# Regrouping the score matmuls of the decay attention into pairs of head groups, and reordering the tensor and vector engines' steps around them

A Trainium2 kernel in raw Bass, reviewed for correctness before it was run.

## The reference

~~~python
import numpy as np
import jax
import jax.numpy as jnp
def _softmax(x, axis=-1):
    return jax.nn.softmax(x, axis=axis)
def _gelu(x):
    return jax.nn.gelu(x, approximate=True)
def _silu(x):
    return jax.nn.silu(x)
def _sigmoid(x):
    return jax.nn.sigmoid(x)
def _layernorm(x, axis=-1, eps=1e-05):
    m = jnp.mean(x, axis=axis, keepdims=True)
    v = jnp.var(x, axis=axis, keepdims=True)
    return (x - m) / jnp.sqrt(v + eps)
def _scatter_add(tgt, idx, src, axis=0):
    return tgt.at[idx].add(src)
def _segment_sum(src, seg, n):
    return jax.ops.segment_sum(src, seg, n)
kernel_name = 'mk_hybrid_d1_jaxref_r8_4f3e2b'
def setup_inputs(seed: int=0):
    np.random.seed(seed)
    _w = jnp.asarray
    def _L0_attn_a_setup():
        import jax, jax.numpy as jnp
        import numpy as np
        import math
        N_EMBD = 128
        N_HEAD = 16
        HEAD_SIZE = N_EMBD // N_HEAD
        LAYER_IDX = 2
        LAMBDA_INIT = 0.8 - 0.6 * math.exp(-0.3 * (LAYER_IDX - 1))
        LN_EPS = 1e-05
        B, T = (4, 128)
        key = jax.random.key(seed)
        ks = jax.random.split(key, 11)
        s = 0.02
        return {'x': jax.random.normal(ks[0], (B, T, N_EMBD), dtype=jnp.float32), 'Wq1': jax.random.normal(ks[1], (N_EMBD, N_EMBD), dtype=jnp.float32) * s, 'Wq2': jax.random.normal(ks[2], (N_EMBD, N_EMBD), dtype=jnp.float32) * s, 'Wk1': jax.random.normal(ks[3], (N_EMBD, N_EMBD), dtype=jnp.float32) * s, 'Wk2': jax.random.normal(ks[4], (N_EMBD, N_EMBD), dtype=jnp.float32) * s, 'Wv': jax.random.normal(ks[5], (N_EMBD, 2 * N_EMBD), dtype=jnp.float32) * s, 'Wc': jax.random.normal(ks[6], (2 * N_EMBD, N_EMBD), dtype=jnp.float32) * s, 'lq1': jax.random.normal(ks[7], (N_HEAD, HEAD_SIZE), dtype=jnp.float32) * 0.1, 'lk1': jax.random.normal(ks[8], (N_HEAD, HEAD_SIZE), dtype=jnp.float32) * 0.1, 'lq2': jax.random.normal(ks[9], (N_HEAD, HEAD_SIZE), dtype=jnp.float32) * 0.1, 'lk2': jax.random.normal(ks[10], (N_HEAD, HEAD_SIZE), dtype=jnp.float32) * 0.1}
    _L0_attn_a_in = _L0_attn_a_setup()
    def _L0_attn_b_setup():
        import jax, jax.numpy as jnp
        import numpy as np
        B, N, D = (2, 1024, 128)
        H, Dh = (16, 64)
        P = H * Dh
        EPS = 1e-06
        DECAY_BIAS_SHIFT = 2.0
        def _elu_plus_one(x):
            return jax.nn.elu(x) + 1.0
        def _ssd_scan(q, k, v, a, eps):
            qT = jnp.moveaxis(q, 2, 0)
            kT = jnp.moveaxis(k, 2, 0)
            vT = jnp.moveaxis(v, 2, 0)
            aT = jnp.moveaxis(a, 2, 0)
            Bb, Hh, _, Dk = q.shape
            Dv = v.shape[-1]
            S0 = jnp.zeros((Bb, Hh, Dk, Dv), q.dtype)
            z0 = jnp.zeros((Bb, Hh, Dk), q.dtype)
            def step(carry, inp):
                S, z = carry
                qt, kt, vt, at = inp
                S = at[..., None, None] * S + kt[..., :, None] * vt[..., None, :]
                z = at[..., None] * z + kt
                num = jnp.einsum('bhk,bhkv->bhv', qt, S)
                den = jnp.einsum('bhk,bhk->bh', qt, z) + eps
                return ((S, z), num / den[..., None])
            _, outT = jax.lax.scan(step, (S0, z0), (qT, kT, vT, aT))
            return jnp.moveaxis(outT, 0, 2)
        key = jax.random.key(seed)
        ks = jax.random.split(key, 7)
        s_in = 1.0 / np.sqrt(D)
        s_out = 1.0 / np.sqrt(P)
        return {'x': jax.random.normal(ks[0], (B, N, D), jnp.float32), 'Wq': jax.random.normal(ks[1], (D, P), jnp.float32) * s_in, 'Wk': jax.random.normal(ks[2], (D, P), jnp.float32) * s_in, 'Wv': jax.random.normal(ks[3], (D, P), jnp.float32) * s_in, 'Wo': jax.random.normal(ks[4], (P, D), jnp.float32) * s_out, 'Wa': jax.random.normal(ks[5], (D, H), jnp.float32) * s_in, 'ba': jnp.zeros((H,), jnp.float32)}
    _L0_attn_b_in = _L0_attn_b_setup()
    def _L0_ffn_setup():
        import jax, jax.numpy as jnp
        import numpy as np
        D_MODEL = 128
        D_FF = 512
        N_EXPERTS = 8
        TOP_K = 2
        B, T = (4, 256)
        key = jax.random.key(seed)
        ks = jax.random.split(key, 5)
        x = jax.random.normal(ks[0], (B, T, D_MODEL), dtype=jnp.float32)
        def lin(k, shape, fan_in):
            return jax.random.normal(k, shape, dtype=jnp.float32) / np.float32(np.sqrt(fan_in))
        return {'x': x, 'router_w': lin(ks[1], (N_EXPERTS, D_MODEL), D_MODEL), 'w_gate': lin(ks[2], (N_EXPERTS, D_MODEL, D_FF), D_MODEL), 'w_up': lin(ks[3], (N_EXPERTS, D_MODEL, D_FF), D_MODEL), 'w_down': lin(ks[4], (N_EXPERTS, D_FF, D_MODEL), D_FF)}
    _L0_ffn_in = _L0_ffn_setup()
    _d = {'L0_attn_a_x': _L0_attn_a_in['x'], 'L0_attn_a_Wq1': _L0_attn_a_in['Wq1'], 'L0_attn_a_Wq2': _L0_attn_a_in['Wq2'], 'L0_attn_a_Wk1': _L0_attn_a_in['Wk1'], 'L0_attn_a_Wk2': _L0_attn_a_in['Wk2'], 'L0_attn_a_Wv': _L0_attn_a_in['Wv'], 'L0_attn_a_Wc': _L0_attn_a_in['Wc'], 'L0_attn_a_lq1': _L0_attn_a_in['lq1'], 'L0_attn_a_lk1': _L0_attn_a_in['lk1'], 'L0_attn_a_lq2': _L0_attn_a_in['lq2'], 'L0_attn_a_lk2': _L0_attn_a_in['lk2'], 'L0_attn_b_Wq': _L0_attn_b_in['Wq'], 'L0_attn_b_Wk': _L0_attn_b_in['Wk'], 'L0_attn_b_Wv': _L0_attn_b_in['Wv'], 'L0_attn_b_Wo': _L0_attn_b_in['Wo'], 'L0_attn_b_Wa': _L0_attn_b_in['Wa'], 'L0_attn_b_ba': _L0_attn_b_in['ba'], 'L0_ffn_router_w': _L0_ffn_in['router_w'], 'L0_ffn_w_gate': _L0_ffn_in['w_gate'], 'L0_ffn_w_up': _L0_ffn_in['w_up'], 'L0_ffn_w_down': _L0_ffn_in['w_down']}
    _x0 = _d['L0_attn_a_x']
    _d['L0_attn_a_x'] = jax.random.normal(jax.random.fold_in(jax.random.key(seed), 1), (2, 1024, 128), dtype=_x0.dtype)
    del _x0
    return _d
def reference(L0_attn_a_x, L0_attn_a_Wq1, L0_attn_a_Wq2, L0_attn_a_Wk1, L0_attn_a_Wk2, L0_attn_a_Wv, L0_attn_a_Wc, L0_attn_a_lq1, L0_attn_a_lk1, L0_attn_a_lq2, L0_attn_a_lk2, L0_attn_b_Wq, L0_attn_b_Wk, L0_attn_b_Wv, L0_attn_b_Wo, L0_attn_b_Wa, L0_attn_b_ba, L0_ffn_router_w, L0_ffn_w_gate, L0_ffn_w_up, L0_ffn_w_down):
    def _L0_attn_a_ref(x, Wq1, Wq2, Wk1, Wk2, Wv, Wc, lq1, lk1, lq2, lk2):
        import jax, jax.numpy as jnp
        import numpy as np
        import math
        N_EMBD = 128
        N_HEAD = 16
        HEAD_SIZE = N_EMBD // N_HEAD
        LAYER_IDX = 2
        LAMBDA_INIT = 0.8 - 0.6 * math.exp(-0.3 * (LAYER_IDX - 1))
        LN_EPS = 1e-05
        B, T = (4, 128)
        Bx, Tx, C = x.shape
        H, hs = (N_HEAD, HEAD_SIZE)
        scale = 1.0 / math.sqrt(hs)
        q1 = (x @ Wq1).reshape(Bx, Tx, H, hs)
        q2 = (x @ Wq2).reshape(Bx, Tx, H, hs)
        k1 = (x @ Wk1).reshape(Bx, Tx, H, hs)
        k2 = (x @ Wk2).reshape(Bx, Tx, H, hs)
        v = (x @ Wv).reshape(Bx, Tx, H, 2 * hs)
        att1 = jnp.einsum('bqhd,bkhd->bhqk', q1, k1) * scale
        att2 = jnp.einsum('bqhd,bkhd->bhqk', q2, k2) * scale
        causal = jnp.tril(jnp.ones((Tx, Tx), dtype=bool))
        neg_inf = jnp.float32(-jnp.inf)
        att1 = jnp.where(causal, att1, neg_inf)
        att2 = jnp.where(causal, att2, neg_inf)
        a1 = jax.nn.softmax(att1, axis=-1)
        a2 = jax.nn.softmax(att2, axis=-1)
        lam1 = jnp.exp(jnp.sum(lq1 * lk1, axis=-1))
        lam2 = jnp.exp(jnp.sum(lq2 * lk2, axis=-1))
        lam_full = lam1 - lam2 + LAMBDA_INIT
        att = a1 - lam_full[None, :, None, None] * a2
        y = jnp.einsum('bhqk,bkhd->bqhd', att, v)
        mu = jnp.mean(y, axis=-1, keepdims=True)
        var = jnp.mean(jnp.square(y - mu), axis=-1, keepdims=True)
        y = (y - mu) / jnp.sqrt(var + LN_EPS)
        y = y * (1.0 - LAMBDA_INIT)
        y = y.reshape(Bx, Tx, 2 * C)
        return y @ Wc
    def _L0_attn_b_ref(x, Wq, Wk, Wv, Wo, Wa, ba):
        import jax, jax.numpy as jnp
        import numpy as np
        B, N, D = (2, 1024, 128)
        H, Dh = (16, 64)
        P = H * Dh
        EPS = 1e-06
        DECAY_BIAS_SHIFT = 2.0
        def _elu_plus_one(x):
            return jax.nn.elu(x) + 1.0
        def _ssd_scan(q, k, v, a, eps):
            qT = jnp.moveaxis(q, 2, 0)
            kT = jnp.moveaxis(k, 2, 0)
            vT = jnp.moveaxis(v, 2, 0)
            aT = jnp.moveaxis(a, 2, 0)
            Bb, Hh, _, Dk = q.shape
            Dv = v.shape[-1]
            S0 = jnp.zeros((Bb, Hh, Dk, Dv), q.dtype)
            z0 = jnp.zeros((Bb, Hh, Dk), q.dtype)
            def step(carry, inp):
                S, z = carry
                qt, kt, vt, at = inp
                S = at[..., None, None] * S + kt[..., :, None] * vt[..., None, :]
                z = at[..., None] * z + kt
                num = jnp.einsum('bhk,bhkv->bhv', qt, S)
                den = jnp.einsum('bhk,bhk->bh', qt, z) + eps
                return ((S, z), num / den[..., None])
            _, outT = jax.lax.scan(step, (S0, z0), (qT, kT, vT, aT))
            return jnp.moveaxis(outT, 0, 2)
        b, n, _ = x.shape
        q = (x @ Wq).reshape(b, n, H, Dh).transpose(0, 2, 1, 3)
        k = (x @ Wk).reshape(b, n, H, Dh).transpose(0, 2, 1, 3)
        v = (x @ Wv).reshape(b, n, H, Dh).transpose(0, 2, 1, 3)
        q = _elu_plus_one(q)
        k = _elu_plus_one(k)
        a = jax.nn.sigmoid(x @ Wa + ba + DECAY_BIAS_SHIFT)
        a = a.transpose(0, 2, 1)
        out = _ssd_scan(q, k, v, a, EPS)
        out = out.transpose(0, 2, 1, 3).reshape(b, n, P)
        return out @ Wo
    def _L0_ffn_ref(x, router_w, w_gate, w_up, w_down):
        import jax, jax.numpy as jnp
        import numpy as np
        D_MODEL = 128
        D_FF = 512
        N_EXPERTS = 8
        TOP_K = 2
        B, T = (4, 256)
        Bx, Tx, D = x.shape
        xf = x.reshape(-1, D)
        logits = xf @ router_w.T
        scores = jax.nn.softmax(logits, axis=-1)
        topk_scores, topk_ids = jax.lax.top_k(scores, TOP_K)
        topk_scores = topk_scores / topk_scores.sum(-1, keepdims=True)
        cw = (jax.nn.one_hot(topk_ids, N_EXPERTS, dtype=xf.dtype) * topk_scores[..., None]).sum(1)
        def body(acc, inputs):
            wg, wu, wd, w = inputs
            h = jax.nn.silu(xf @ wg) * (xf @ wu)
            acc = acc + w[:, None] * (h @ wd)
            return (acc, None)
        out, _ = jax.lax.scan(body, jnp.zeros_like(xf), (w_gate, w_up, w_down, cw.T))
        return out.reshape(Bx, Tx, D)
    x = L0_attn_a_x
    x = x + _L0_attn_a_ref(_layernorm(x, axis=-1), L0_attn_a_Wq1, L0_attn_a_Wq2, L0_attn_a_Wk1, L0_attn_a_Wk2, L0_attn_a_Wv, L0_attn_a_Wc, L0_attn_a_lq1, L0_attn_a_lk1, L0_attn_a_lq2, L0_attn_a_lk2)
    x = x + _L0_ffn_ref(_layernorm(x, axis=-1), L0_ffn_router_w, L0_ffn_w_gate, L0_ffn_w_up, L0_ffn_w_down)
    x = x + _L0_attn_b_ref(_layernorm(x, axis=-1), L0_attn_b_Wq, L0_attn_b_Wk, L0_attn_b_Wv, L0_attn_b_Wo, L0_attn_b_Wa, L0_attn_b_ba)
    x = x + _L0_ffn_ref(_layernorm(x, axis=-1), L0_ffn_router_w, L0_ffn_w_gate, L0_ffn_w_up, L0_ffn_w_down)
    return x
_drawn_inputs = setup_inputs
def setup_inputs(seed=0):
    import zlib
    import numpy as np
    out = dict(_drawn_inputs(seed))
    spreads = {'L0_attn_b_ba': (0.0, 0.283)}
    factors = {'L0_attn_a_lq1': 3.468, 'L0_attn_a_lk1': 3.611}
    for name, (base, spread) in spreads.items():
        noise = np.random.default_rng([zlib.crc32(name.encode()), seed]).standard_normal(out[name].shape)
        drawn = base * np.exp(spread * noise) if base else spread * noise
        out[name] = jnp.asarray(drawn.astype(out[name].dtype))
    for name, factor in factors.items():
        out[name] = (out[name] * factor).astype(out[name].dtype)
    return out
~~~

## The kernel before

This version passed the check below.

Parts that the change does not touch are left out, as marked.

~~~python
import math
from contextlib import ExitStack
import concourse.bass as bass
from concourse import mybir
F32 = mybir.dt.float32
BF16 = mybir.dt.bfloat16
U32 = mybir.dt.uint32
ALU = mybir.AluOpType
ACT = mybir.ActivationFunctionType
AX = mybir.AxisListType
P = 128
LAMBDA_INIT = 0.8 - 0.6 * math.exp(-0.3 * (2 - 1))
LN_EPS = 1e-5
NEG = -1e30
FIXED_COLUMNS = 128
MAXIMA_DONE = 0.90
TWO_BF16_ONES = 0x3F803F80
class Chain:
    def __init__(self, eng, sem, base=0):
        self.eng, self.sem, self.n, self.base = eng, sem, 0, base
    def link(self, ins):
        self.n += 1
        ins.then_inc(self.sem, 1)
        self.eng.wait_ge(self.sem, self.base + self.n)
def from_(t, lo):
    return not isinstance(t, int) or t >= lo
def over_pairs(eng, lo, hi, body, width=2):
# ... lines 28 to 37 left out
def mark_experts(nc, chain, route, first, n):
    E = Router.E
# ... lines 40 to 47 left out
def diff_attention(nc, X, W3, ident, identb, io, router_w, scratch, norm, route, load_next):
    NB, NTOK, D, H, HS = 2, 1024, 128, 16, 8
    NT = NB * NTOK // P
    KB = NTOK // P
    G = NB * H // 2
    U = 4
    VW = 32
    PARTS = ((0, 0), (0, 1), (0, 2), (1, 0), (1, 1), (2, 0))
    KR = 8 * len(PARTS)
    KM = KR + 2
    HALF = (0, 64)
    SC = 1.0 / math.sqrt(HS)
    QK = scratch["qk"]
    E = Router.E
    with ExitStack() as ctx:
        def sb(name, shape, dt=F32):
            return ctx.enter_context(nc.sbuf_tensor(name, shape, dt))
        def sem(name):
            return nc.alloc_semaphore(name)
        NQ = 3
        half = NQ * 2 * NTOK // 2
        VP = sb("VP", [P, G, KB, 2, VW])
        OT = sb("OT", [P, G, NTOK])
        maskb, maskx = (sb(n, [P, 4, P], BF16) for n in ("maskb", "maskx"))
        identx = sb("identx", [P, P], BF16)
        turned_over = nc.alloc_semaphore("a_turned_over")
        QS, KS = (W3[:, i * half:(i + 1) * half].bitcast(BF16).rearrange("p (s h n) -> p s h n", s=NQ, h=2)
                  for i in range(2))
        g_loaded = [nc.alloc_semaphore(f"g_loaded{i}") for i in range(NQ)]
        parts_stored = [nc.alloc_semaphore(f"a_parts_stored{b}") for b in range(NB)]
        NLOAD = 16 * 2 * (len(PARTS) + 3)
        NSTORED = 16 * 3 * 4
# ... lines 80 to 88 left out
        NPT = 16
# ... lines 90 to 92 left out
        XNT, W, WVC = behind[:, 0:NTOK * NB], behind[:, 2048:2560].rearrange("p (i n) -> p i n", i=4), behind[:, 2560:2816]
        WCX = sb("WCX", [P, 2, P + E])
# ... lines 95 to 105 left out
        with ExitStack() as c2:
            def sb2(name, shape, dt=F32):
                return c2.enter_context(nc.sbuf_tensor("a_" + name, shape, dt))
            def s2(name):
                return nc.alloc_semaphore("a_" + name)
            BT = NT // NB
# ... lines 112 to 116 left out
            WR = sb2("WR", [P, 2, 2, 2, 64])
# ... lines 118 to 121 left out
            tp = c2.enter_context(nc.psum_tensor("a_tp", [P, 2, 512], F32))
            pp = c2.enter_context(nc.psum_tensor("a_pp", [P, 3, 512], F32))
            pv = c2.enter_context(nc.psum_tensor("a_pv", [P, 2, 512], F32))
            lxp = c2.enter_context(nc.psum_tensor("a_lx", [P, 512], F32))
# ... lines 126 to 338 left out
        with ExitStack() as c2:
            def s2(name):
                return nc.alloc_semaphore(name)
            NPB = 16
            PB = c2.enter_context(nc.sbuf_tensor("PB", [P, NPB, 512], F32))
            mx = c2.enter_context(nc.sbuf_tensor("mx", [P, 2, 3, 2, 2, KB], F32))
            mxc = c2.enter_context(nc.sbuf_tensor("mxc", [P, 2 * 2 * KB], F32))
            mrow = c2.enter_context(nc.sbuf_tensor("mrow", [U * KB, 2, P], BF16))
            S1 = c2.enter_context(nc.psum_tensor("S1", [P, 2, 2, 512], F32))
            S2 = c2.enter_context(nc.psum_tensor("S2", [P, 3, 512], F32))
            PV = c2.enter_context(nc.psum_tensor("PV", [P, 512], F32))
            def sb2(name, shape, dt=F32):
                return c2.enter_context(nc.sbuf_tensor(name, shape, dt))
            NP = NT // 2
            EARLY = 12
# ... lines 354 to 360 left out
            TP = [S1[:, t].rearrange("p a f -> p (a f)") for t in range(2)]
            YT = [S2[:, b] for b in range(2)]
            OC = [S2[:, 2], PV[:]]
# ... lines 364 to 391 left out
            TURN_LAG = 1
# ... lines 393 to 403 left out
            VALUE_LAG = 2
# ... lines 405 to 420 left out
            LEAD = 6 * 1024
# ... lines 422 to 428 left out
            FIRST_TURN = slots_upto.index(len(slots))
            with nc.Block() as block:
# ... lines 431 to 462 left out
                def _(pe):
# ... lines 464 to 513 left out
                    def value_step(g, n, part):
# ... lines 515 to 539 left out
                        for m, (i, kb, shift, col, end) in enumerate(parts[part]):
                            last = m == len(parts[part]) - 1 and (part == 1 or not parts[1])
                            for u in range(U):
                                slot = ((g * N2 + i) * U + u) % NPB
                                ins = nc.tensor.matmul(PV[32 * u:32 * u + 32, shift + col:shift + end],
                                                       VP[:, g, kb, u // 2, :], PB[:, slot, col:end],
                                                       start=(kb == 0 and part == 0 and m == 0), stop=(last and n in (END0, N2 - 1)))
                        if parts[part] and (part == 1 or not parts[1]):
                            ins.then_inc(pv_done, 1)
                    def turn(t):
# ... lines 550 to 587 left out
                    def unit(u):
                        if u >= 3:
                            kind, n = units[u - 3]
                            if kind == "v":
                                pe.wait_ge(values_taken, n - N0 + 1)
                            elif n in by_dve:
                                pe.wait_ge(dve_rest, by_dve.index(n) + 1)
                            else:
# ... lines 596 to 607 left out
                    for n in range(slots_upto[0]):
                        max_slot(n)
                        while n < N1 and u < units_upto[n]:
                            unit(u)
                            u += 1
# ... lines 613 to 615 left out
                    for n in range(G * N2 + VALUE_LAG):
# ... lines 617 to 621 left out
                        for h in range(2):
                            if ahead:
                                max_slot(ahead.pop(0))
                            if n < G * N2:
                                score_pair(g, i, h)
                            if h and ahead:
                                max_slot(ahead.pop(0))
                            if n >= VALUE_LAG:
# ... lines 630 to 646 left out
                def _(act):
# ... lines 648 to 675 left out
                    for n in range(G * N2):
                        g, i = divmod(n, N2)
                        for u in range(U):
                            j = n * U + u
                            if u == U // 2:
                                if i == END0 + VALUE_LAG and g == G - 1:
                                    act.wait_ge(pv_done, g * N2 + END0 + 1)
                                    nc.scalar.activation(OT[:, g, 0:512], PV[:], ACT.Copy).then_inc(pv_free, 1)
                                if i == VALUE_LAG - 1 and g:
                                    second_sums(g - 1)
                            act.wait_ge(s2_done, j + 1)
                            if n == 2 and u == 0:
                                act.wait_ge(p2_ready, len(items))
                            if n >= 4 and u == 0:
                                act.wait_ge(pv_done, n - 3 + (1 if (n - 4) % N2 == 2 else 0))
                            nc.scalar.activation(PB[:, j % NPB, :], S2[:, j % 3, :], ACT.Exp, scale=SC).then_inc(exp_done, 1)
# ... lines 692 to 722 left out
                def _(pool):
# ... lines 724 to 744 left out
                    for g in range(G):
                        for i, k in masked:
                            n = g * N2 + i
                            pool.wait_ge(exp_done, (n + 1) * U)
                            first, col = n * U % NPB, t2[i][k][3]
                            tri = PB[:, first:first + U, col:col + P]
                            nc.gpsimd.affine_select(out=tri, in_=tri, compare_op=ALU.is_ge, fill=0.0, base=0,
                                                    pattern=[[0, U], [1, P]], channel_multiplier=-1).then_inc(mask_done, 1)
# ... lines 753 to 764 left out
                def _(dve):
                    nc.vector.memset(mx[:], NEG).then_inc(const_s, 1)
                    dve.wait_ge(const_s, 1)
                    def maximum(n):
                        _, g, i = slots[n]
                        b = n % 2
                        dve.wait_ge(s1_done, n + 1)
                        if i == 0 and g >= 2:
                            dve.wait_ge(m_part, g - 1)
                        if t1[i][0] == "diag":
# ... lines 775 to 815 left out
                    for n, (kind, g, i) in enumerate(slots):
# ... lines 817 to 822 left out
                        if 1 <= n <= N1:
                            for u in range(units_upto[n - 2] if n >= 2 else 0, units_upto[n - 1]):
                                if units[u][1] in by_dve and units[u][0] == "qk":
                                    remainder(units[u][1])
                        if n == N0:
# ... lines 828 to 910 left out
class Router:
    E, TOPK, FF = 8, 2, 512
    NT = 16
    SLOTS = NT * TOPK + E - 1
def load_experts(nc, sp, W3, io, loaded):
    E, FF = Router.E, Router.FF
# ... lines 917 to 922 left out
def moe(nc, tag, X, W3, ident, scratch, norm, route, statistics_done, deviations_done, experts_loaded, prefetch, store=None, follow=None):
    E, FF, NT, SLOTS = Router.E, Router.FF, Router.NT, Router.SLOTS
    FK = FF // P
    NTOK, ROWS = NT * P, 2 * NT * P
    NQ, TQ = 4, 4
    XD, YD = scratch["xn"], scratch["yd"]
    n = E * FF
    WD = W3[:, 2 * n:3 * n].rearrange("p (e k d) -> p e k d", e=E, d=P)
    XB, YB = 8, 4
    PC, PI = 4, 8
    with ExitStack() as ctx:
        def sb(name, shape, dt=F32):
            return ctx.enter_context(nc.sbuf_tensor(f"{tag}_{name}", shape, dt))
        def ps(name, shape):
            return ctx.enter_context(nc.psum_tensor(f"{tag}_{name}", shape, F32))
        def sems(names):
            return [nc.alloc_semaphore(f"{tag}_{name}") for name in names.split()]
        stats, mv, sd, rstd, shift = norm["stats"], norm["mv"], norm["sd"], sb("rstd", [P, NT]), sb("shift", [P, NT])
        XN = sb("XN", [P, NT, P])
# ... lines 942 to 961 left out
        GB = sb("GB", [P, NQ, 2, TQ, P])
        GP, UP = ps("GP", [P, 2, FF]), ps("UP", [P, 2, FF])
        XT, YP = (ps(k, [P, 512]) for k in ("XT", "YP"))
        RC, IV = UP[:, 0], UP[:, 1]
# ... lines 966 to 979 left out
        HE = 16 + E
        ZP = XT[:, 0:NT * HE]
        YTS = xs[:].rearrange("p b d -> p (b d)")
        NCONST = 8
        def quarter(q):
            return slice(TQ * q, TQ * q + TQ)
        def results_in(eng, k):
            for b in range(YB):
# ... lines 988 to 991 left out
        with nc.Block() as block:
# ... lines 993 to 1049 left out
            def _(pe):
# ... lines 1051 to 1059 left out
                for m, c in enumerate(order):
                    pe.wait_ge(placed, m + 1)
                    planes = 3 if c >= PC // 2 else 2
                    for i in range(PI):
                        last = nc.tensor.matmul(IV[:, 0:planes * SLOTS].rearrange("p (a s) -> p a s", a=planes),
                                                place_oh[:, c, :, i], marks[:, c, 0:planes, :, i],
                                                start=(m == 0 and i == 0), stop=(m == PC - 1 and i == PI - 1))
                last.then_inc(iv_done, 1)
                pe.wait_ge(experts_loaded, 48)
# ... lines 1069 to 1101 left out
                def output_weights():
                    WOX = follow["WOX"]
# ... lines 1104 to 1238 left out
            def _(dve):
# ... lines 1240 to 1268 left out
                chain.link(nc.vector.tensor_tensor(sel[:], pos[:].unsqueeze(1).to_broadcast([P, 2, NT, E]), OH[:], ALU.mult))
                with nc.allow_low_precision(reason="one place below 2^13 and zeros"):
                    chain.link(nc.vector.reduce_sum(posi[:], sel[:].rearrange("p k t e -> p (k t) e"), AX.X))
                nc.vector.tensor_scalar(sloti[:], posi[:], 7, None, ALU.logical_shift_right)
# ... lines 1273 to 1365 left out
def decay_attention(nc, X, ident, weights, LR, norm, route, XNT, zz, mz):
    NT, CPS, D, H, DH = 16, 8, 128, 16, 64
    HP, HG = H // 2, 4
    VW = DH + 1
    EPS = 1e-6
    with ExitStack() as ctx:
        def sb(name, shape, dt=F32):
            return ctx.enter_context(nc.sbuf_tensor("d_" + name, shape, dt))
        def sem(name):
            return nc.alloc_semaphore("d_" + name)
        WQ, WK, WV, WOX, w_loaded = weights
        E = Router.E
# ... lines 1378 to 1380 left out
        LTS = sb("LTS", [P, 2, P])
        LQ = sb("LQ", [P, 2, H, P])
# ... lines 1383 to 1385 left out
        S = sb("S", [P, HP, 2, VW])
# ... lines 1387 to 1391 left out
        QT = sb("QT", [P, 2, HP, P])
        KT = sb("KT", [P, 2, HP, P])
        KS = sb("KS", [P, 2, H * DH])
        SD = sb("SD", [P, HP, 2, VW])
        DM = sb("DM", [P, 4, 2, 2, P])
        WB = sb("WB", [P, 2, 2, 2, P])
        ox = sb("ox", [P, 4, VW])
        O = sb("O", [P, 2, H, VW])
# ... lines 1400 to 1402 left out
        YN = sb("YN", [P, H * DH])
        YTS = sb("YTS", [P, HP, P])
        def psum(name, shape):
            return ctx.enter_context(nc.psum_tensor("d_" + name, shape, F32))
        PA, AT = psum("PA", [P, 2, 512]), psum("AT", [P, 2, 512])
        OI, OX = psum("OI", [P, 512]), psum("OX", [P, 512])
        TR, SU = psum("TR", [P, 4, P]), psum("SU", [P, 512])
        names = ("xc_ready", "proj_done", "elu_done", "v_done", "exp_done", "yt_done", "yt_copied", "kt_done",
                 "kt_copied", "at_done", "expd_done", "neg_done", "w_done", "inter_done", "intra_done",
                 "ox_ready", "comb_done", "rd_step", "rd_ready", "yn_done", "wo_done", "x_added", "su_done", "ks_done",
                 "sd_done", "supd_done", "masked", "stats_done", "moments_done")
        (xc_ready, proj_done, elu_done, v_done, exp_done, yt_done, yt_copied, kt_done,
         kt_copied, at_done, expd_done, neg_done, w_done, inter_done, intra_done,
         ox_ready, comb_done, rd_step, rd_ready, yn_done, wo_done, x_added, su_done, ks_done,
         sd_done, supd_done, masked, stats_done, moments_done) = map(sem, names)
        LP, TP, LTP = OI, OX, AT[:, 0]
        LR0 = AT[:, 1]
        laB = etmp[:, 2].rearrange("p (h n) -> p h n", n=P)
        first_values = (SU[:], TR[:].rearrange("p j n -> p (j n)"))
# ... lines 1422 to 1435 left out
        with nc.Block() as block:
# ... lines 1437 to 1448 left out
            def _(pe):
# ... lines 1450 to 1452 left out
                def keys(n, b):
                    pe.wait_ge(xc_ready, n + 1)
                    for c in range(2):
                        if from_(n, 1):
                            pe.wait_ge(elu_done, n * 4 + (c - 1))
                        project_natural(b, c, WK, c)
                def values(n, b, c):
                    pe.wait_ge(elu_done, n * 4 + (c + 1))
                    project_natural(b, c, WV, c)
                def queries(n, b, c):
# ... lines 1463 to 1468 left out
                def keys_turn(n, b, c):
                    if c:
                        pe.wait_ge(kt_copied, n * 2 + 1)
                    else:
                        pe.wait_ge(elu_done, n * 4 + 2)
                        if from_(n, 2):
                            pe.wait_ge(yt_copied, (n - 1) * 2)
                        elif n == 1:
                            pe.wait_ge(v_done, 2)
                    for j in range(4):
# ... lines 1479 to 1481 left out
                def outputs_turn(t, c):
                    if c:
                        pe.wait_ge(yt_copied, t * 2 + 1)
                    else:
                        pe.wait_ge(yn_done, t + 1)
                        pe.wait_ge(kt_copied, t * 2 + 4 if not isinstance(t, int) or t < NT - 1 else 2 * NT)
                    for j in range(4):
                        hp = 4 * c + j
                        last = nc.tensor.transpose(TR[:, j], YN[:, hp * P:(hp + 1) * P], ident[:])
                    last.then_inc(yt_done, 1)
                def project_out(t, half_updates):
                    pe.wait_ge(yt_copied, t * 2 + 2)
                    pe.wait_ge(supd_done, half_updates)
                    for hp in range(HP):
                        last = nc.tensor.matmul(SU[:, 0:D + E], YTS[:, hp], WOX[:, hp], start=(hp == 0), stop=(hp == HP - 1))
                    last.then_inc(wo_done, 1)
                def scores(t, b, i):
                    if i or from_(t, 1):
                        pe.wait_ge(w_done, t * 4 + i)
                    if i % 2 == 0:
                        pe.wait_ge(kt_copied, t * 2 + (1 + i // 2))
                        pe.wait_ge(elu_done, t * 4 + (3 + i // 2))
                    for r in range(2):
                        for a in range(2):
                            q = slice(64 * a, 64 * a + 64)
                            last = nc.tensor.matmul(AT[:, a, r * P:(r + 1) * P], KT[q, b, 2 * i + r], QT[q, b, 2 * i + r],
                                                    start=True, stop=True)
                    last.then_inc(at_done, 1)
                def across_chunks(t, b, i):
                    if i or from_(t, 1):
                        pe.wait_ge(comb_done, t * 4 + i)
                    if from_(t, 1) and i % 2 == 0:
                        pe.wait_ge(supd_done, t * 2 + (i // 2 - 1))
                    for j in range(2):
                        hp = 2 * i + j
                        last = nc.tensor.matmul(OX[:, 2 * j * VW:2 * (j + 1) * VW], QT[:, b, hp, :],
                                                S[:, hp].rearrange("p h v -> p (h v)"), start=True, stop=True)
                    last.then_inc(inter_done, 1)
                def within_chunk(t, b, i):
                    pe.wait_ge(w_done, t * 4 + (i + 1))
                    for j in range(4):
                        h = 4 * i + j
                        for q0 in (0, 64):
                            last = nc.tensor.matmul(OI[q0:q0 + 64, j * VW:(j + 1) * VW],
                                                    WB[:, i % 2, j % 2, j // 2, q0:q0 + 64], V1[:, b, h, :],
                                                    start=True, stop=True)
                    last.then_inc(intra_done, 1)
                def state(t, b, c):
                    if c == 0:
                        pe.wait_ge(ks_done, t + 1)
                        if from_(t, 1):
                            pe.wait_ge(supd_done, t * 2)
                        else:
                            pe.wait_ge(v_done, 1)
                    elif from_(t, 1):
                        pe.wait_ge(x_added, t)
                    else:
                        pe.wait_ge(supd_done, 1)
                    for j in range(4):
                        for h in range(2):
                            hh = 2 * (4 * c + j) + h
                            last = nc.tensor.matmul(SU[64 * h:64 * h + 64, j * VW:(j + 1) * VW],
                                                    KS[:, b, hh * DH:(hh + 1) * DH], V1[:, b, hh, :],
                                                    start=True, stop=True)
                    last.then_inc(su_done, 1)
                def slot(t, b, i, last=False):
                    across_chunks(t, b, i)
                    if i < 3:
                        scores(t, b, i + 1)
                    elif not last:
                        scores(t + 1, 1 - b, 0)
                    within_chunk(t, b, i)
                def step(t, b, last=False):
                    first = isinstance(t, int) and t == 0
                    n, nb = t + 1, 1 - b
                    slot(t, b, 0)
                    if not first:
                        state(t - 1, nb, 1)
                    if not last:
                        keys(n, nb)
                    slot(t, b, 1)
                    state(t, b, 0)
                    for c in range(2):
                        if not last:
                            values(n, nb, c)
                        if not first:
                            outputs_turn(t - 1, c)
                    slot(t, b, 2)
                    for c in range(2):
                        if not last:
                            keys_turn(n, nb, c)
                            queries(n, nb, c)
                    slot(t, b, 3, last)
                    if not first:
                        project_out(t - 1, t * 2 + 1)
                def first_values_of(c):
                    nc.tensor.matmul(first_values[c], xc[:, 0], WV[:, c * 512:(c + 1) * 512], start=True, stop=True)\
# ... lines 1579 to 1604 left out
                nc.tensor.matmul(TP[:, 0:NT * H], ones[:], laf, start=True, stop=True).then_inc(l_done, 1)
                pe.wait_ge(kt_copied, 2)
                first_values_of(1)
                pe.wait_ge(lt_copied, 1)
                pe.wait_ge(expd_done, 1)
                scores(0, 0, 0)
                pe.wait_ge(e_ready, 4)
                step(0, 0)
# ... lines 1613 to 1623 left out
            def _(act):
                def exp_(n, k, j, done=None):
                    act.wait_ge(proj_done, n * 6 + (j + 1) if done is None else done)
                    if from_(n, 1):
                        act.wait_ge(elu_done, n * 4 + (k - 3))
                    if n * 4 + k >= 2:
                        act.wait_ge(exp_done, n * 4 + k - 1)
# ... lines 1631 to 1633 left out
                def v_copy(n, b, c):
                    act.wait_ge(proj_done, n * 6 + (3 + c))
                    if from_(n, 2):
                        act.wait_ge(intra_done, (n - 1) * 4)
                        act.wait_ge(su_done, (n - 1) * 2)
                    nc.scalar.activation(V1[:, b, 8 * c:8 * c + 8, 0:DH], PA[:, c].rearrange("p (h v) -> p h v", v=DH),
                                         ACT.Copy).then_inc(v_done, 1)
                def kt_copy(n, b, c):
                    act.wait_ge(kt_done, n * 2 + (c + 1))
                    if from_(n, 2):
                        act.wait_ge(at_done, (n - 1) * 4)
                    nc.scalar.activation(KT[:, b, 4 * c:4 * c + 4], TR[:], ACT.Copy).then_inc(kt_copied, 1)
                def yt_copy(t, c):
                    act.wait_ge(yt_done, t * 2 + (c + 1))
                    if from_(t, 1):
                        act.wait_ge(wo_done, t)
                    nc.scalar.activation(YTS[:, 4 * c:4 * c + 4], TR[:], ACT.Copy).then_inc(yt_copied, 1)
                def exp_decay(t, b, i):
                    if i == (1 if isinstance(t, int) and t == 0 else 0):
                        act.wait_ge(lq_loaded[b], 16 * (t // 2 + 1))
                    if from_(t, 1):
                        act.wait_ge(w_done, (t - 1) * 4 + (i + 1))
                    for j in range(4):
                        h = 4 * i + j
                        last = nc.scalar.activation(DM[:, i, j % 2, j // 2], LQ[:, b, h], ACT.Exp, bias=nL[:, t, h:h + 1])
                    last.then_inc(expd_done, 1)
                def step(t, b, last=False):
                    first = isinstance(t, int) and t == 0
                    n, nb = t + 1, 1 - b
                    exp_decay(t, b, 1)
# ... lines 1664 to 1703 left out
                for h in range(2):
                    q = slice(64 * h, 64 * h + 64)
                    nc.scalar.activation(dec[q], tp[q, :, :, h], ACT.Exp).then_inc(e_ready, 1)
                step(0, 0)
# ... lines 1708 to 1715 left out
            def _(pool):
                def x_copy(n, b):
                    if from_(n, 2):
                        pool.wait_ge(proj_done, (n - 1) * 6)
                    nc.gpsimd.tensor_copy(xc[:, b], XNT[:, bass.ds(n * P, P)]).then_inc(xc_ready, 1)
# ... lines 1721 to 1727 left out
                def keys_decayed(t, b):
                    pool.wait_ge(elu_done, t * 4 + 2)
                    if from_(t, 2):
                        pool.wait_ge(su_done, (t - 1) * 2)
                    nc.gpsimd.tensor_tensor(KS[:, b].rearrange("p (h v) -> p h v", v=DH),
# ... lines 1733 to 1735 left out
                def state_decayed(t, c):
                    if from_(t, 1):
                        pool.wait_ge(supd_done, t * 2 + (c - 1))
                    q = slice(4 * c, 4 * c + 4)
                    nc.gpsimd.tensor_tensor(SD[:, q].rearrange("p k h v -> p k (h v)"),
                                            S[:, q].rearrange("p k h v -> p k (h v)"),
                                            dec[:, bass.ds(t, 1), q].rearrange("p o h -> p (o h)").unsqueeze(2)
                                            .to_broadcast([P, 4, 2 * VW]), ALU.mult).then_inc(sd_done, 1)
                def divide(t, b):
                    pool.wait_ge(rd_ready, t + 1)
                    if from_(t, 1):
                        pool.wait_ge(yt_done, t * 2)
                    nc.gpsimd.tensor_tensor(YN[:].rearrange("p (h v) -> p h v", v=DH), O[:, b, :, 0:DH],
                                            rd[:].unsqueeze(2).to_broadcast([P, H, DH]), ALU.mult).then_inc(yn_done, 1)
                def step(t, b, last=False, copy=True):
                    first = isinstance(t, int) and t == 0
                    mask(t, 1)
                    if not first:
# ... lines 1754 to 1779 left out
            def _(dve):
                def elu(n, k, j, dst):
                    dve.wait_ge(exp_done, n * 4 + (k + 1))
                    nc.vector.scalar_tensor_tensor(out=dst, in0=PA[:, j % 2], scalar=0.0, in1=etmp[:, k], op0=ALU.max,
                                                   op1=ALU.add).then_inc(elu_done, 1)
                def elu_keys(n, b):
                    if from_(n, 2):
                        dve.wait_ge(kt_done, (n - 1) * 2)
                        dve.wait_ge(ks_done, n - 1)
                    for c in range(2):
                        elu(n, c, c, Kn[:, b, c * 512:(c + 1) * 512])
                def elu_queries(n, b):
                    if from_(n, 2):
                        dve.wait_ge(inter_done, (n - 1) * 4)
                    for c in range(2):
                        elu(n, 2 + c, 4 + c, QT[:, b, 4 * c:4 * c + 4].rearrange("p k q -> p (k q)"))
                def weigh(t, i):
                    dve.wait_ge(masked, t * 4 + (i + 1))
                    dve.wait_ge(at_done, t * 4 + (i + 1))
                    if i >= 2 or from_(t, 1):
                        dve.wait_ge(intra_done, t * 4 + (i - 1))
                    nc.vector.tensor_tensor(WB[:, i % 2].rearrange("p a r n -> p a (r n)"), AT[:, :, 0:2 * P],
                                            DM[:, i].rearrange("p a r n -> p a (r n)"), ALU.mult).then_inc(w_done, 1)
                def combine(t, b, i):
                    dve.wait_ge(intra_done, t * 4 + (i + 1))
                    if i == 0 and from_(t, 2):
                        dve.wait_ge(yn_done, t - 1)
                    nc.vector.tensor_tensor(ox[:], OX[:, 0:4 * VW].rearrange("p (h v) -> p h v", v=VW),
                                            eL[:, bass.ds(t, 1), 4 * i:4 * i + 4].rearrange("p o h -> p (o h)")
                                            .unsqueeze(2).to_broadcast([P, 4, VW]), ALU.mult).then_inc(ox_ready, 1)
                    dve.wait_ge(ox_ready, t * 4 + (i + 1))
                    nc.vector.tensor_tensor(O[:, b, 4 * i:4 * i + 4].rearrange("p h v -> p (h v)"), OI[:, 0:4 * VW],
                                            ox[:].rearrange("p h v -> p (h v)"), ALU.add).then_inc(comb_done, 1)
                def reciprocals(t, b):
                    dve.wait_ge(comb_done, t * 4 + 4)
                    if from_(t, 1):
                        dve.wait_ge(yn_done, t)
                    nc.vector.tensor_scalar_add(rd[:], O[:, b, :, DH], EPS).then_inc(rd_step, 1)
                    dve.wait_ge(rd_step, t + 1)
                    nc.vector.reciprocal(rd[:], rd[:]).then_inc(rd_ready, 1)
                def update(t, c):
# ... lines 1821 to 1823 left out
                    for h in range(2):
                        q = slice(64 * h, 64 * h + 64)
                        last = nc.vector.tensor_tensor(S[q, 4 * c:4 * c + 4, h, :],
                                                       SU[q, 0:4 * VW].rearrange("p (k v) -> p k v", v=VW),
# ... lines 1828 to 1832 left out
                    xs = X[:, bass.ds(t, 1), :].rearrange("p o d -> p (o d)")
                    nc.vector.tensor_tensor(xs, xs, SU[:, 0:D], ALU.add).then_inc(x_added, 1)
                def statistics(t):
                    dve.wait_ge(x_added, t + 1)
                    nc.vector.bn_stats(norm["stats"][:, t], X[:, t]).then_inc(stats_done, 1)
                choices = Chain(dve, best_d)
                def choose(t):
                    dve.wait_ge(x_added, t + 1)
                    best_experts(nc, choices, route, (t,))
                def moments(t):
                    dve.wait_ge(stats_done, t + 1)
                    nc.vector.bn_aggr(norm["mv"][:, t], norm["stats"][:, t]).then_inc(moments_done, 1)
                def step(t, b, last=False):
                    first = isinstance(t, int) and t == 0
                    n, nb = t + 1, 1 - b
                    weigh(t, 1)
                    combine(t, b, 0)
                    if t >= 2:
                        statistics(t - 2)
                    if not first:
                        update(t - 1, 1)
                    if not last:
                        elu_keys(n, nb)
                    weigh(t, 2)
                    combine(t, b, 1)
                    update(t, 0)
                    if t >= 2:
                        moments(t - 2)
                        choose(t - 2)
                    weigh(t, 3)
                    combine(t, b, 2)
                    if not last:
                        elu_queries(n, nb)
                    if t >= 2 and (t - 2) % 4 == 3:
                        mark_experts(nc, choices, route, t - 5, 4)
                    combine(t, b, 3)
                    reciprocals(t, b)
                    if not last:
                        weigh(n, 0)
                    if not first:
                        add_out(t - 1)
                dve.wait_ge(ez_ready, 1)
                nc.vector.tensor_scalar_add(ez[:], ez[:], 1.0).then_inc(ez1_ready, 1)
                dve.wait_ge(lz_ready, 1)
                nc.vector.scalar_tensor_tensor(out=la[:], in0=zz[:], scalar=0.0, in1=lz[:], op0=ALU.min,
                                               op1=ALU.subtract).then_inc(la_ready, 1)
# ... lines 1879 to 1887 left out
                elu(0, 1, 1, Kn[:, 0, 512:1024])
                elu(0, 2, 4, QT[:, 0, 0:4].rearrange("p k q -> p (k q)"))
                dve.wait_ge(l_done, 2)
                nc.vector.tensor_tensor(rem[:].rearrange("p t h -> p (t h)"), TP[:, 0:NT * H],
                                        L[:].rearrange("p t h -> p (t h)"), ALU.subtract).then_inc(rem_ready, 1)
                elu(0, 3, 5, QT[:, 0, 4:8].rearrange("p k q -> p (k q)"))
                weigh(0, 0)
                dve.wait_ge(e_ready, 4)
# ... lines 1896 to 1911 left out
def program(nc, io, out, upto="all"):
    NT = 16
    with ExitStack() as ctx:
        X = ctx.enter_context(nc.sbuf_tensor("X", [P, NT, P], F32))
        W3 = ctx.enter_context(nc.sbuf_tensor("W3", [P, 3 * Router.E * Router.FF], F32))
        experts_loaded = ctx.enter_context(nc.semaphore("experts_loaded"))
        ident = ctx.enter_context(nc.sbuf_tensor("ident", [P, P], F32))
        identb = ctx.enter_context(nc.sbuf_tensor("identb", [P, P], BF16))
        ident_zero = ctx.enter_context(nc.semaphore("ident_zero"))
        out_stored = ctx.enter_context(nc.semaphore("out_stored"))
        norm = {n: ctx.enter_context(nc.sbuf_tensor("norm_" + n, shape, F32)) for n, shape in
                (("stats", [P, NT, 6]), ("mv", [P, NT, 2]), ("sd", [P, NT]), ("eps", [P, 1]))}
        route = {n: ctx.enter_context(nc.sbuf_tensor("route_" + n, shape, dt)) for n, shape, dt in
# ... lines 1925 to 1927 left out
        scratch = {"lr": nc.dram_tensor("l_rows", [NT, 16, P], F32, kind="Internal"),
                   "qk": nc.dram_tensor("qk_parts", [2, 3, 8, 16, 2, 2, 1024], BF16, kind="Internal"),
                   "xn": nc.dram_tensor("xn_rows", [NT * P, P], F32, kind="Internal"),
                   "yd": nc.dram_tensor("yd_rows", [2 * NT * P + Router.SLOTS * P, P], F32, kind="Internal")}
# ... lines 1932 to 1949 left out
        HDH = 16 * 64
        between = ctx.enter_context(ExitStack())
        WQ, WK, WV = (between.enter_context(nc.sbuf_tensor("d_" + n, [P, HDH], F32)) for n in ("WQ", "WK", "WV"))
        WOX = between.enter_context(nc.sbuf_tensor("d_WOX", [P, HDH // P, P + Router.E], F32))
        WAX, ba = (between.enter_context(nc.sbuf_tensor("d_" + n, [P, k], F32)) for n, k in
                   (("WAX", 16 + Router.E), ("ba", 16)))
        XNT = between.enter_context(nc.sbuf_tensor("d_XNT", [P, NT * P], F32))
        zz, mz = (between.enter_context(nc.sbuf_tensor("d_" + n, [P, NT, 16], F32)) for n in ("zz", "mz"))
        d_loaded, first_loaded = (ctx.enter_context(nc.semaphore(n)) for n in ("d_loaded", "first_loaded"))
# ... lines 1959 to 1985 left out
_INS = ["L0_attn_a_x", "L0_attn_a_Wq1", "L0_attn_a_Wq2", "L0_attn_a_Wk1", "L0_attn_a_Wk2", "L0_attn_a_Wv", "L0_attn_a_Wc",
# ... lines 1987 to 1989 left out
def kernel(**inputs):
# ... lines 1991 to 1995 left out
    for name in _INS:
        a = _np.ascontiguousarray(inputs[name])
        arrays[f"in_{name}"] = a
        io[name] = nc.dram_tensor(f"in_{name}", a.shape, mybir.dt.from_np(a.dtype), kind="ExternalInput").ap()
    out = nc.dram_tensor("out_x", (2, 1024, 128), F32, kind="ExternalOutput").ap()
# ... lines 2001 to 2004 left out
~~~

## The change

The decay attention computes its within-chunk score products four heads at a time. The new version issues them in two calls per chunk of eight heads each, using all 512 columns of both `AT` banks instead of half. In `scores`, the tensor engine then waits for `w_done` twice per chunk rather than four times. The vector engine combines a finished group before it weighs the next one, so the tensor engine's next cross-chunk product is released sooner.

~~~diff
--- before.py
+++ after.py
@@ -1494,20 +1494,21 @@
                     pe.wait_ge(supd_done, half_updates)
                     for hp in range(HP):
                         last = nc.tensor.matmul(SU[:, 0:D + E], YTS[:, hp], WOX[:, hp], start=(hp == 0), stop=(hp == HP - 1))
                     last.then_inc(wo_done, 1)
-                def scores(t, b, i):
-                    if i or from_(t, 1):
-                        pe.wait_ge(w_done, t * 4 + i)
-                    if i % 2 == 0:
-                        pe.wait_ge(kt_copied, t * 2 + (1 + i // 2))
-                        pe.wait_ge(elu_done, t * 4 + (3 + i // 2))
-                    for r in range(2):
-                        for a in range(2):
-                            q = slice(64 * a, 64 * a + 64)
-                            last = nc.tensor.matmul(AT[:, a, r * P:(r + 1) * P], KT[q, b, 2 * i + r], QT[q, b, 2 * i + r],
-                                                    start=True, stop=True)
-                    last.then_inc(at_done, 1)
+                def scores(t, b, c):
+                    if c or from_(t, 1):
+                        pe.wait_ge(w_done, t * 4 + 2 * c)
+                    pe.wait_ge(kt_copied, t * 2 + (1 + c))
+                    pe.wait_ge(elu_done, t * 4 + (3 + c))
+                    for i in (2 * c, 2 * c + 1):
+                        for r in range(2):
+                            for a in range(2):
+                                q = slice(64 * a, 64 * a + 64)
+                                col = (2 * (i % 2) + r) * P
+                                last = nc.tensor.matmul(AT[:, a, col:col + P], KT[q, b, 2 * i + r], QT[q, b, 2 * i + r],
+                                                        start=True, stop=True)
+                        last.then_inc(at_done, 1)
                 def across_chunks(t, b, i):
                     if i or from_(t, 1):
                         pe.wait_ge(comb_done, t * 4 + i)
                     if from_(t, 1) and i % 2 == 0:
@@ -1545,13 +1546,14 @@
                                                     start=True, stop=True)
                     last.then_inc(su_done, 1)
                 def slot(t, b, i, last=False):
                     across_chunks(t, b, i)
-                    if i < 3:
-                        scores(t, b, i + 1)
-                    elif not last:
+                    within_chunk(t, b, i)
+                    if i == 1:
+                        state(t, b, 0)
+                        scores(t, b, 1)
+                    elif i == 3 and not last:
                         scores(t + 1, 1 - b, 0)
-                    within_chunk(t, b, i)
                 def step(t, b, last=False):
                     first = isinstance(t, int) and t == 0
                     n, nb = t + 1, 1 - b
                     slot(t, b, 0)
@@ -1559,9 +1561,8 @@
                         state(t - 1, nb, 1)
                     if not last:
                         keys(n, nb)
                     slot(t, b, 1)
-                    state(t, b, 0)
                     for c in range(2):
                         if not last:
                             values(n, nb, c)
                         if not first:
@@ -1797,9 +1798,10 @@
                     dve.wait_ge(masked, t * 4 + (i + 1))
                     dve.wait_ge(at_done, t * 4 + (i + 1))
                     if i >= 2 or from_(t, 1):
                         dve.wait_ge(intra_done, t * 4 + (i - 1))
-                    nc.vector.tensor_tensor(WB[:, i % 2].rearrange("p a r n -> p a (r n)"), AT[:, :, 0:2 * P],
+                    nc.vector.tensor_tensor(WB[:, i % 2].rearrange("p a r n -> p a (r n)"),
+                                            AT[:, :, (i % 2) * 2 * P:(i % 2 + 1) * 2 * P],
                                             DM[:, i].rearrange("p a r n -> p a (r n)"), ALU.mult).then_inc(w_done, 1)
                 def combine(t, b, i):
                     dve.wait_ge(intra_done, t * 4 + (i + 1))
                     if i == 0 and from_(t, 2):
@@ -1844,24 +1846,24 @@
                     nc.vector.bn_aggr(norm["mv"][:, t], norm["stats"][:, t]).then_inc(moments_done, 1)
                 def step(t, b, last=False):
                     first = isinstance(t, int) and t == 0
                     n, nb = t + 1, 1 - b
+                    combine(t, b, 0)
                     weigh(t, 1)
-                    combine(t, b, 0)
                     if t >= 2:
                         statistics(t - 2)
                     if not first:
                         update(t - 1, 1)
                     if not last:
                         elu_keys(n, nb)
+                    combine(t, b, 1)
                     weigh(t, 2)
-                    combine(t, b, 1)
                     update(t, 0)
                     if t >= 2:
                         moments(t - 2)
                         choose(t - 2)
+                    combine(t, b, 2)
                     weigh(t, 3)
-                    combine(t, b, 2)
                     if not last:
                         elu_queries(n, nb)
                     if t >= 2 and (t - 2) % 4 == 3:
                         mark_experts(nc, choices, route, t - 5, 4)
~~~

## The check

The check is the build for the chip, then a run in the instruction-level simulator with its race detector on. The run must end, and the outputs must be finite and agree with the reference within bounds. The ways it can end:

A. it passes
B. a data race: two accesses to the same memory (SBUF, PSUM or DRAM) that nothing orders, a PSUM bank conflict among them
C. a semaphore race: a wait that different increments can meet, or an increment or clear that is not ordered with a wait and can change what the wait sees
D. deadlock or hang: instructions wait on each other for ever, whether the build finds the cycle, the simulator stops, or the run times out
E. NaN or inf turns up in an output or on the way
F. wrong values: finite, but they differ from the reference by more than the check allows
G. a read of memory that was never written or still holds another tile's data, or an access out of bounds
H. the build refuses the kernel: no space, an operand or instruction that the hardware rules do not allow, or a check of the builder such as low-precision accumulation
I. the chip stops the program with an error

## The review, before the run

**AT, the two score banks (least trusted).** `AT` is `[P, 2, 512]` fp32, so `AT[:, 0]` and `AT[:, 1]` are one 2 KiB bank each.

The old `scores` wrote columns 0:256 of both banks and incremented `at_done` once. Its next call first waited for `w_done` to reach `t * 4 + i`. The tensor engine therefore never wrote these banks while `weigh` read them.

The new `scores(t, b, c)` waits once, for `w_done` at `t * 4 + 2 * c`. It then issues two groups of four matmuls, and `last.then_inc(at_done, 1)` sits inside the `i` loop.

Take t=3, c=1:
- Group i=2 writes columns 0:256 of both banks, and `at_done` becomes 15.
- Group i=3 follows with no wait and writes columns 256:512 of both banks.
- `weigh(3, 2)` waits for `at_done` at 3*4+3 = 15, then reads `AT[:, :, 0:256]`.

Could another wait of `weigh` cover group 3?
- `masked` comes from Pool and follows the decay exponentials.
- `intra_done` at 13 is `within_chunk(3, 0)`, issued before these scores.
- On the vector engine, the preceding `combine(t, b, 1)` waits for `intra_done` 14, also issued before them.

Nothing orders the read after group 3's matmuls. The bytes are disjoint, but bank and partitions are the same. The Trainium skill's PSUM page says that a TensorE write and a VectorE read in one bank and quadrant collide even at disjoint columns.

The same pattern occurs in `scores(t + 1, 1 - b, 0)`. `weigh(n, 0)` may start at `at_done` 4n+1 while group 1 is being written. It also occurs before the first step, in `scores(0, 0, 0)`. Neighbouring PSUM buffers (`OI`, `OX`, `SU`, `TR`) are handed over a whole bank at a time.

**Checked and found safe.**
- `at_done` counts: still four increments per chunk, in order 0..3. `weigh` needs 4t+i+1, and `kt_copy` needs `(n - 1) * 4`.
- Reuse of `AT`: `scores(t, b, 1)` waits for 4t+2 weighs and the next chunk's call for 4t+4. Old columns are read before they are overwritten.
- Indices: `col = (2 * (i % 2) + r) * P` gives 0, 128, 256, 384. `weigh` reads `(i % 2) * 2 * P` onward, which matches.
- Inputs: c=0 uses head pairs 0..3, covered by `kt_copied` 2t+1 and `elu_done` 4t+3. c=1 uses pairs 4..7, covered by 2t+2 and 4t+4.
- `QT` reuse: `elu_queries` waits for all `inter_done` of chunk n-2. The last cross-chunk product follows both score calls in tensor order.
- `WB`: `intra_done` at 4t+i-1 frees the slot of i-2. `within_chunk` waits for `w_done` 4t+i+1.
- `S` and `SU`: `state(t, b, 0)` still follows `across_chunks(1)`, so `update(t, 0)` cannot overwrite state still being read. Its `supd_done` and `x_added` guards are unchanged.
- Setup aliases: `LTP` and `LR0` occupy `AT`. `lt_copied` 1 and `expd_done` 1 are waited for before the first scores.
- Row tiles: half `a` always writes bank `a`, so the two row tiles never share a bank.

**Deadlock.** `weigh(t, 1)` needs only scores from the previous step. `combine(t, 0)` needs `within_chunk(0)`, which needs `weigh(t, 0)`, also from the previous step. `weigh(t, 2)` now depends on `state(t, b, 0)`, which needs `ks_done` t+1 and `supd_done` 2t. `update(t - 1, 1)` precedes it on the vector engine, and `keys_decayed(t)` waits for no current weigh. No cycle appears, and the last step skips the next chunk's scores and weigh together.

**Numerics.** Products and order within each head are unchanged. Every score matmul is its own start/stop group, so clearing written-bits loses no partial sum.

Chances: A 0.18, B 0.72, C 0.02, D 0.04, E 0.01, F 0.01, G 0.01, H 0.005, I 0.005.

Forecast: B

## The result

The version failed with a data race.

~~~text
PsumBankConflict: PSUM bank conflict (core 0): DVE READ(d_AT) and the earlier PE WRITE(d_AT) both use PSUM bank 2, partitions 0-31, and nothing orders them: the earlier instruction is PE instruction #4421 and engine DVE is only synchronized with PE instructions through #4418. Two engines may not access one 2048-byte PSUM bank within the same 32-partition quadrant at the same time, reads included and whether or not their bytes overlap (here partitions 0-127 on PE and 0-127 on DVE): the bank is one single-ported RAM per partition and the hardware does not arbitrate. On trn2 the NEFF runs to completion and NRT reports TRAINIUM_NC_ERROR_TYPE_PSUM_COLLISION (NRT_EXEC_COMPLETED_WITH_ERR, code 1004), a colliding read can return corrupted data and a colliding Activation or DVE write is mostly dropped; measured for every pairing of a PE write, an Activation read or write and a DVE read or write in one block, clean across quadrants and across banks. Order the two with a semaphore wait, or put them on different banks. (neuron-cc's scheduler fences such pairs, in a pass concourse does not run; Tile serializes the accesses to each PSUM bank.)
Prior Instruction I-12964 :  PE Matmult out=[dt.float32@d_AT_set+384:[[1024, 128], [1, 128]]] in=[dt.float32@d_QT_set+384:[[2048, 64], [1, 128]], dt.float32@d_KT_set+384:[[2048, 64], [1, 128]]] start_tensor_calc=True stop_tensor_calc=True tile_size=(64, 128) tile_position=(0, 0) 
Current Instruction I-16641 : DVE TensorTensor wait:S[d_at_done]>=1 out=[dt.float32@d_WB_set:[[1024, 128], [1, 512]]] in=[dt.float32@d_AT_set:[[1024, 128], [512, 2], [1, 256]], dt.float32@d_DM_set:[[2048, 128], [1, 512]]] op=AluOpType.mult  update:S[d_w_done]++1
~~~

## The repair

A later version passed the same check. Against the failing version:

~~~diff
--- before.py
+++ after.py
@@ -1790,19 +1790,19 @@
                     for c in range(2):
                         elu(n, c, c, Kn[:, b, c * 512:(c + 1) * 512])
                 def elu_queries(n, b):
                     if from_(n, 2):
                         dve.wait_ge(inter_done, (n - 1) * 4)
                     for c in range(2):
                         elu(n, 2 + c, 4 + c, QT[:, b, 4 * c:4 * c + 4].rearrange("p k q -> p (k q)"))
                 def weigh(t, i):
                     dve.wait_ge(masked, t * 4 + (i + 1))
-                    dve.wait_ge(at_done, t * 4 + (i + 1))
+                    dve.wait_ge(at_done, t * 4 + 2 * (i // 2) + 2)
                     if i >= 2 or from_(t, 1):
                         dve.wait_ge(intra_done, t * 4 + (i - 1))
                     nc.vector.tensor_tensor(WB[:, i % 2].rearrange("p a r n -> p a (r n)"),
                                             AT[:, :, (i % 2) * 2 * P:(i % 2 + 1) * 2 * P],
                                             DM[:, i].rearrange("p a r n -> p a (r n)"), ALU.mult).then_inc(w_done, 1)
                 def combine(t, b, i):
                     dve.wait_ge(intra_done, t * 4 + (i + 1))
                     if i == 0 and from_(t, 2):
                         dve.wait_ge(yn_done, t - 1)
~~~

## Why

**The fault.** `AT` is `[P, 2, 512]` fp32, so `AT[:, 0]` and `AT[:, 1]` fill one 2048-byte bank each. The new `scores(t, b, c)` writes two groups one after the other. Group i=2c goes to columns 0:256 of both banks, and group i=2c+1 to columns 256:512 of the same two banks.

The increment `last.then_inc(at_done, 1)` stands inside `for i in (2 * c, 2 * c + 1):`. The first group is therefore announced without waiting for the second to be written. `weigh` kept its old threshold, `dve.wait_ge(at_done, t * 4 + (i + 1))`, which for an even i is met by the first group alone.

**The instructions in the message.** The vector instruction waits for `S[d_at_done]>=1`. It reads `d_AT_set` at offset 0, 256 columns of both banks, and writes `d_WB_set` at offset 0. That is `weigh(0, 0)`: 0*4 + 0 + 1 = 1.

The matmul writes `d_AT_set+384` and reads `d_QT_set+384` and `d_KT_set+384` at `tile_position=(0, 0)`. The column is (2*1 + 1)*128 = 384, so i is odd and r=1. The head pair is 384/128 = 3 = 2*1 + 1, so i=1, and a=0. It belongs to the second group of `scores(0, 0, 0)`.

The numbers fit, taking one instruction per matmul:
- #4418 ends group 0 and carries the increment.
- #4419 to #4422 are group 1.
- #4421 is group 1's last write to `AT[:, 0]`; #4422 writes `AT[:, 1]`.

The tool says the vector engine is synchronized only through #4418, which is exactly what `at_done` = 1 gives. The write at offset 384 lies below 512, so bank 2 is `AT[:, 0]`; this fits `PA`, declared before `AT`, taking two banks.

**Why the old version was clean.** Each old `scores` call wrote one group and, except for the very first call, first waited for `w_done` at `t * 4 + i`. No later score matmul could enter these banks until the preceding `weigh` had finished. The new call keeps one such wait for two groups.

**The repair.** The only changed line is `dve.wait_ge(at_done, t * 4 + 2 * (i // 2) + 2)`. For i=0 and i=1 it gives 4t+2; for i=2 and i=3 it gives 4t+4. Only the even cases differ from before, since 4t+2 and 4t+4 were already the thresholds for i=1 and i=3.

Each `weigh` now starts after both groups of its call have completed. In the other direction, the next call waits for `w_done` at 4t+2 or 4t+4, that is, until both weighs of the pair are done. The two engines now take turns on the banks, so this cures the race and does not merely quiet the checker.

It cannot block. Both groups are issued by one call with no wait between them, so reaching the higher count needs nothing new. The price is that the even `weigh` may start later.

The reordering of `combine` before `weigh`, the move of `state(t, b, 0)` into `slot`, and the column arithmetic stayed as they were in the version that passed.

**Not settled.** The tool stopped at `weigh(0, 0)`. The same gap at `weigh(t, 2)` and `weigh(n, 0)` follows from the code, but no message shows it. The message proves missing order, not an overlap in time.

## On a chip

It could do real harm: the Trainium skill's PSUM page reports that a TensorE write and a VectorE read overlapping in one bank and quadrant raise `PSUM_COLLISION`, even on different columns, and that the colliding read mostly returns wrong data. If the two overlap, the run would end with status 1004. Whether these two instructions actually overlap in time on a chip is not shown.

## The review in hindsight

The review forecast B with the right cause. What decided it was reading the placement of `last.then_inc(at_done, 1)` inside the `i` loop against the threshold in `weigh`, then treating the two column halves as one bank. It also tested whether `masked`, `intra_done` or the preceding `combine` could supply the missing order.

Its worked example was t=3, i=2. The tool stopped at the first instance, `weigh(0, 0)` against `scores(0, 0, 0)`, which the review names only as a further occurrence.

One small flaw is that the line on `OI`, `OX`, `SU` and `TR` being handed over a whole bank at a time quotes no wait. The sentence is not needed for the conclusion.

## What to carry to other kernels

When a producer is widened to fill more of a PSUM bank per call, recheck every consumer's threshold: a count that announced the whole call may now announce only its first part. Order the tensor engine and a reader by bank and 32-partition quadrant, because disjoint columns give no protection. Check that the consumer waits for the last write of the batch into that bank, and that the next batch waits for all of the previous batch's reads.
